# A change to a kernel

A Trainium2 kernel in Tile for eight cores. Each change is traced through the code before it is run; then its result is given, and at the end why.

## The inputs

From the reference program:

~~~python
kernel_name = 'mk_conv_attn_hybrid_d2_conv_nchw384_r2_3d1904'
~~~

The reference program's inputs, by name, type and shape, before any split over the cores:

~~~text
x: bfloat16 [16, 192, 32, 32]
L0_conv_ln_g: bfloat16 [192, 32, 32]
L0_conv_ln_b: bfloat16 [192, 32, 32]
L0_conv_wq_p: bfloat16 [8, 24, 24]
L0_conv_bq_p: bfloat16 [8, 24]
L0_conv_wq_d: bfloat16 [192, 1, 3, 3]
L0_conv_bq_d: bfloat16 [192]
L0_conv_wk_p: bfloat16 [8, 24, 24]
L0_conv_bk_p: bfloat16 [8, 24]
L0_conv_wk_d: bfloat16 [192, 1, 3, 3]
L0_conv_bk_d: bfloat16 [192]
L0_conv_wv_p: bfloat16 [8, 24, 24]
L0_conv_bv_p: bfloat16 [8, 24]
L0_conv_wv_d: bfloat16 [192, 1, 3, 3]
L0_conv_bv_d: bfloat16 [192]
L0_conv_alpha: bfloat16 [8]
L0_conv_w_f: bfloat16 [192, 192]
L0_conv_b_f: bfloat16 [192]
L1_attn_W_qkv: bfloat16 [576, 192]
L1_attn_W_proj: bfloat16 [192, 192]
L1_attn_b_proj: bfloat16 [192]
L1_ffn_gate_w: bfloat16 [192, 4]
L1_ffn_gate_b: bfloat16 [4]
L1_ffn_w1: bfloat16 [4, 192, 768]
L1_ffn_b1: bfloat16 [4, 768]
L1_ffn_w2: bfloat16 [4, 768, 192]
L1_ffn_b2: bfloat16 [4, 192]
~~~

## The kernel

This version passes the check below. Parts that the changes do not touch are left out, as marked.

~~~python
import numpy as np
import ml_dtypes
import concourse.bass as bass
import concourse.tile as tile
from concourse import mybir
from concourse.libnrt import PhysicalAddress
from concourse.kernels.custom_comms.operand import get_peer_info
F32 = mybir.dt.float32
BF = mybir.dt.bfloat16
ACT = mybir.ActivationFunctionType
OP = mybir.AluOpType
AX = mybir.AxisListType
NI = 2
THRESH = 6143.5
SC = 32 ** -0.5
ALL = ("core_a", "core_b", "hbm")
def input_shard_spec():
    return {"x": (ALL, None, None, None)}
def logical_to_pa(arm, rank):
    want = arm.logical - arm.logical % 8 + rank
    for pnc in range(8):
        pa = PhysicalAddress(arm.pa.node_id, arm.pa.rid, pnc)
        if pa.to_logical() == want:
            return pa
    raise AssertionError("rank not on this chip")
def kernel(tc, ins, outs):
    nc = tc.nc
    ins = {k: v[tuple(slice(None) for _ in v.shape)] for k, v in ins.items()}
    out = outs[0][:, :, :, :]
    V = nc.vector
    S = nc.scalar
    G = nc.gpsimd
    PE = nc.tensor
    pid = nc.sync.partition_id()
    scratch = nc.dram_tensor("gather_scratch", [16, 192, 1024], BF)
# ... lines 36 to 42 left out
    with st:
        const = st.enter_context(tc.sbuf_pool(name="const", bufs=1))
        work = st.enter_context(tc.sbuf_pool(name="work", bufs=2))
        small = st.enter_context(tc.sbuf_pool(name="small", bufs=2))
        st2 = ExitStack()
        persist = st.enter_context(tc.sbuf_pool(name="persist", bufs=1))
        xs1p = st.enter_context(tc.sbuf_pool(name="xs1p", bufs=1))
        setup = st2.enter_context(tc.sbuf_pool(name="setup", bufs=1))
        st.enter_context(tc.manual_schedule(engines={mybir.EngineType.PE, mybir.EngineType.Activation, mybir.EngineType.SP, mybir.EngineType.Pool}))
        ps = st.enter_context(tc.psum_pool(name="ps", bufs=4))
        ps2 = st.enter_context(tc.psum_pool(name="ps2", bufs=2))
        def pa(shape, dt=F32):
            t = ps.tile([128, 512], F32, tag="a", name="pa")
            return t
        xin = ins["x"]
        def cview(t):
            return t.rearrange("(k j p) a b -> k p j (a b)", j=4, k=2)
        eps = const.tile([128, 1], F32, name="eps")
        V.memset(eps[:], 1e-5)
        S.preload_act_table_set("natural_log_exp_and_others")
        xraw = [setup.tile([96, 2, 1024], BF, name=f"xraw{b}") for b in range(NI)]
        gsb = setup.tile([96, 2, 1024], BF, name="gsb")
        bsb = setup.tile([96, 2, 1024], BF, name="bsb")
        natw = setup.tile([96, 3, 2, 25], BF, name="natw")
        wdn = setup.tile([96, 3, 2, 9], BF, name="wdn")
        bdn = setup.tile([96, 3, 2], BF, name="bdn")
# ... lines 69 to 78 left out
        wqn = setup.tile([96, 6, 192], BF, name="wqn")
        nc.sync.dma_start(out=wqn[:], in_=ins["L1_attn_W_qkv"].rearrange("(h f) c -> f h c", f=96))
        wpn = setup.tile([96, 2, 192], BF, name="wpn")
        nc.sync.dma_start(out=wpn[:], in_=ins["L1_attn_W_proj"].rearrange("(j p) f -> p j f", p=96))
        wfn = setup.tile([96, 2, 8, 32], BF, name="wfn")
# ... lines 84 to 86 left out
        bpj = setup.tile([96, 2], BF, name="bpj")
        nc.sync.dma_start(out=bpj[:], in_=ins["L1_attn_b_proj"].rearrange("(j p) -> p j", p=96))
        bpr = setup.tile([97, 192], BF, name="bpr")
        nc.sync.dma_start(out=bpr[96:97, :], in_=ins["L1_attn_b_proj"].unsqueeze(0))
        alf = setup.tile([128, 8], BF, name="alf")
        nc.sync.dma_start(out=alf[:], in_=ins["L0_conv_alpha"].partition_broadcast(128))
        resw = const.tile([97, 2, 96], BF, name="resw")
# ... lines 94 to 96 left out
        ident = const.tile([128, 128], BF, name="ident")
        G.memset(ident[:], 1.0)
        G.affine_select(out=ident[:], in_=ident[:], pattern=[[-1, 128]], compare_op=OP.is_equal, fill=0.0, base=0, channel_multiplier=1)
        avg = const.tile([96, 96], F32, name="avg")
        V.memset(avg[:], 1.0 / 96.0)
        wqk = const.tile([128, 8, 3, 64], BF, name="wqk")
        wv = const.tile([128, 8, 3, 32], BF, name="wv")
        G.memset(wqk[:].bitcast(F32), 0.0)
        G.memset(wv[:].bitcast(F32), 0.0)
        wA = setup.tile([96, 3, 2, 9, 32], BF, name="wA")
# ... lines 107 to 109 left out
        for b in range(NI):
            xs.append((xs1p if b else setup).tile([128, 8, 34 * 32], BF, name=f"xs{b}"))
            xc.append(persist.tile([100, 2, 1024], BF, name=f"xc{b}"))
# ... lines 113 to 118 left out
        def image_ln_gen(b):
            st6 = small.tile([96, 4, 6], F32, name="st6")
            for k in range(4):
                V.bn_stats(out=st6[:, k, :], in_=xraw[b][:, k // 2, (k % 2) * 512:(k % 2) * 512 + 512])
            mv = small.tile([96, 2], F32, name="mv")
            V.bn_aggr(out=mv[:], in_=st6[:])
            me = small.tile([96, 2], F32, name="me")
            V.tensor_copy(me[:, 0:1], mv[:, 0:1])
            V.scalar_tensor_tensor(out=me[:, 1:2], in0=mv[:, 0:1], scalar=mv[:, 0:1], in1=mv[:, 1:2], op0=OP.mult, op1=OP.add)
            p = pa(None)
            PE.matmul(p[0:96, 0:2], lhsT=avg[:], rhs=me[:], start=True, stop=True)
            mg = small.tile([96, 2], F32, name="mg")
            V.tensor_copy(mg[:], p[0:96, 0:2])
            var = small.tile([96, 1], F32, name="var")
            V.scalar_tensor_tensor(out=var[:], in0=mg[:, 0:1], scalar=mg[:, 0:1], in1=mg[:, 1:2], op0=OP.mult, op1=OP.subtract)
            rs = small.tile([96, 1], F32, name="rs")
            S.activation(var[:], var[:], ACT.Ln, scale=-1.0, bias=eps[0:96])
            S.activation(rs[:], var[:], ACT.Exp, scale=-0.5)
            nm = small.tile([96, 1], F32, name="nm")
# ... lines 138 to 158 left out
        for w in (2, 0, 1):
# ... lines 160 to 162 left out
            p = ps.tile([128, 1024], BF, tag="a", name="p")
# ... lines 164 to 172 left out
        bmask = const.tile([128, 4, 32], F32, name="bmask")
# ... lines 174 to 177 left out
        ral = const.tile([128, 2], F32, name="ral")
        for j in range(4):
            V.reciprocal(ral[32 * j:32 * j + 32, :], alf[32 * j:32 * j + 32].rearrange("p (k j) -> p j k", j=4)[:, j])
        w1 = const.tile([97, 2, 4, 768], BF, name="w1")
# ... lines 182 to 184 left out
        w2 = const.tile([128, 4, 6, 192], BF, name="w2")
        nc.sync.dma_start(out=w2[:], in_=ins["L1_ffn_w2"].rearrange("e (k p) d -> p e k d", p=128))
        gw = const.tile([97, 2, 4], BF, name="gw")
        nc.sync.dma_start(out=gw[0:96], in_=ins["L1_ffn_gate_w"].rearrange("(j p) e -> p j e", p=96))
        nc.sync.dma_start(out=gw[96:97, 0], in_=ins["L1_ffn_gate_b"].unsqueeze(0))
        b2r = persist.tile([32, 192], BF, name="b2r")
        nc.sync.dma_start(out=b2r[:], in_=ins["L1_ffn_b2"].unsqueeze(0).to_broadcast([8, 4, 192]))
        b2b = const.tile([32, 8, 192], BF, name="b2b")
        G.affine_select(out=b2b[:], in_=b2r[:].unsqueeze(1).to_broadcast([32, 8, 192]), pattern=[[-4, 8], [0, 192]], compare_op=OP.is_ge, fill=0.0, base=0, channel_multiplier=1)
        G.affine_select(out=b2b[:], in_=b2b[:], pattern=[[4, 8], [0, 192]], compare_op=OP.is_ge, fill=0.0, base=3, channel_multiplier=-1)
        wfT = const.tile([128, 2, 192], BF, name="wfT")
        wT = const.tile([96, 2, 3, 6, 32], BF, name="wT")
        w2T = const.tile([97, 2, 192], BF, name="w2T")
        def weight_prep():
            for k in range(2):
                p = ps.tile([128, 1024], BF, tag="a", name="p")
# ... lines 201 to 204 left out
            for ch in range(2):
                p = ps.tile([128, 1024], BF, tag="a", name="p")
# ... lines 207 to 211 left out
            wpT = setup.tile([96, 2, 192], BF, name="wpT")
            p = ps.tile([128, 1024], BF, tag="a", name="p")
# ... lines 214 to 217 left out
            yield
            p = pa(None)
            for f in range(2):
                for m in range(2):
                    PE.matmul(p[0:96, f * 192:f * 192 + 192], lhsT=wpn[:, m, f * 96:f * 96 + 96], rhs=wpT[:, m, :], start=(m == 0), stop=(m == 1), skip_group_check=True)
            S.copy(w2T[0:96], p[0:96, 0:384].rearrange("p (m c) -> p m c", m=2))
            p = pa(None)
            for m in range(2):
                PE.matmul(p[96:97, 0:192], lhsT=bpj[:, m:m + 1], rhs=wpT[:, m, :], start=(m == 0), stop=(m == 1), skip_group_check=True)
            V.tensor_tensor(out=w2T[96:97, 0, :], in0=p[96:97, 0:192], in1=bpr[96:97, :], op=OP.add)
            yield
        RS = [const.tile([128, 8, 6], F32, name=f"rs{b}") for b in range(NI)]
        ones = const.tile([128, 1], F32, name="ones")
        V.memset(ones[:], 1.0)
        GE = [mybir.EngineType.PE, mybir.EngineType.Activation, mybir.EngineType.DVE, mybir.EngineType.Pool, mybir.EngineType.SP]
        osb = const.tile([96, NI, 2, 1024], BF, name="osb")
# ... lines 234 to 236 left out
        TT = [None, None]
        QKV = [None, None]
        AN = [None, None]
        UT = [work.tile([97, 2, 1024], BF, name=f"uT{b}", bufs=1) for b in range(NI)]
        AT = work.tile([97, 2, 1024], BF, name="aT", bufs=1)
        VA = [work.tile([128, 8, 6, 33], BF, name=f"va{b}", bufs=1) for b in range(NI)]
# ... lines 243 to 246 left out
        GATE = [None, None]
        def conv_gen(b):
            qk = work.tile([128, 8, 512], BF, name="qk", bufs=1)
            vs = work.tile([128, 2, 1024], BF, name="vs", bufs=2)
            conv[b] = (qk, vs)
            def v_part():
                for k in range(2):
                    for half in range(2):
                        p = pa(None)
                        for dy in range(3):
                            c = (16 * half + dy) * 32
                            for i in range(4):
                                PE.matmul(p[32 * i:32 * i + 32, :], lhsT=wv[:, 4 * k + i, dy, :], rhs=xs[b][:, 4 * k + i, c:c + 512],
                                          start=(dy == 0), stop=(dy == 2), skip_group_check=True)
                        (S.copy if half and not b else V.tensor_copy)(vs[:, k, half * 512:half * 512 + 512], p[:, :])
                        yield
            def qk_part():
                for tt in range(8):
                    p = pa(None)
                    for h in range(8):
                        ov = p[:, :].rearrange("p (w h d) -> p h w d", w=2, h=8)[:, h]
# ... lines 268 to 271 left out
                        if h == 3:
                            yield
                    (S.copy if tt % 2 and not b else V.tensor_copy)(qk[:, tt, :], p[:, :])
                    yield
            parts = (v_part, qk_part) if b == 0 else (qk_part, v_part)
            for part in parts:
                yield from part()
        def chan_attn_gen(b):
            qk, vs = conv[b]
            pl = pa(None)
            for k in range(2):
                for tt in range(8):
                    PE.matmul(pl[:, k * 128:k * 128 + 128], lhsT=qk[:, tt, 256 + k * 128:384 + k * 128], rhs=qk[:, tt, k * 128:k * 128 + 128],
                              start=(k == 0 and tt == 0), stop=(tt == 7), skip_group_check=True)
            lg = small.tile([128, 2, 128], F32, name="lg", bufs=1)
            for k in range(2):
                V.scalar_tensor_tensor(out=lg[:, k, :], in0=pl[:, k * 128:k * 128 + 128], scalar=ral[:, k:k + 1], in1=bmask[:].rearrange("p j d -> p (j d)"), op0=OP.mult, op1=OP.add)
            mx = small.tile([128, 2], F32, name="mx")
            V.tensor_reduce(out=mx[:], in_=lg[:], axis=AX.X, op=OP.max)
            V.tensor_scalar(out=mx[:], in0=mx[:], scalar1=-1.0, scalar2=None, op0=OP.mult)
            sm = small.tile([128, 2], F32, name="sm")
# ... lines 293 to 295 left out
            at = small.tile([128, 2, 128], BF, name="at", bufs=1)
            V.tensor_tensor(out=at[:], in0=lg[:], in1=sm[:].unsqueeze(2).to_broadcast([128, 2, 128]), op=OP.mult)
            yield
            p = ps.tile([128, 1024], BF, tag="a", name="p")
            for k in range(2):
                PE.transpose(p[:, k * 128:k * 128 + 128], at[:, k, :], ident[:])
            abd = small.tile([128, 2, 128], BF, name="abd", bufs=1)
            V.tensor_copy(abd[:], p[:, 0:256].rearrange("p (k c) -> p k c", k=2))
            yield
            pm = pa(None)
            for k in range(2):
                PE.matmul(pm[:, k * 192:k * 192 + 192], lhsT=abd[:, k, :], rhs=wfT[:, k, :], start=(k == 0), stop=True, skip_group_check=True)
            mt = small.tile([128, 2, 192], BF, name="mt")
            V.tensor_copy(mt[:], pm[:, 0:384].rearrange("p (k c) -> p k c", k=2))
            yield
            t1 = work.tile([128, 8, 192], F32, name="t1", bufs=2)
            t1s[b] = t1
            for tp in range(4):
                p = pa(None)
                for u in range(2):
                    c = (2 * tp + u) * 128
                    for k in range(2):
                        PE.matmul(p[:, u * 192 + k * 96:u * 192 + k * 96 + 96], lhsT=xc[b][0:97, k, c:c + 128], rhs=resw[:, k, :],
                                  start=(u == 0 and k == 0), stop=False, skip_group_check=True)
                    for k in range(2):
                        PE.matmul(p[:, u * 192:u * 192 + 192], lhsT=vs[:, k, c:c + 128], rhs=mt[:, k, :], start=False, stop=(k == 1), skip_group_check=True)
                (V.tensor_copy if b else S.copy)(t1[:, 2 * tp:2 * tp + 2, :], p[:, 0:384].rearrange("p (t c) -> p t c", t=2))
                yield
        def token_ln_gen(src, dst, split):
            tn = work.tile([128, 8, 192], BF, name="tn", bufs=1)
            for half in range(2):
                h0 = 4 * half
                s6 = small.tile([128, 4, 6], F32, name="s6")
                m2 = small.tile([128, 4, 2], F32, name="m2")
# ... lines 330 to 332 left out
                r8 = small.tile([128, 4], F32, name="r8")
                S.activation(r8[:], m2[:, :, 1], ACT.Ln, bias=eps[:])
                S.activation(r8[:], r8[:], ACT.Exp, scale=-0.5)
                n8 = small.tile([128, 4], F32, name="n8")
# ... lines 337 to 344 left out
        def to_channels(tn, dst, halves=(0, 1)):
            for half in halves:
                pp = ps.tile([128, 1024], BF, tag="a", name="p")
                for q in range(4):
                    for ch in range(2):
                        PE.transpose(pp[0:96, ch * 512 + q * 128:ch * 512 + q * 128 + 128], tn[:, half * 4 + q, ch * 96:ch * 96 + 96], ident[:])
                V.tensor_copy(dst[0:96, :, half * 512:half * 512 + 512], pp[0:96, :].rearrange("p (c t) -> p c t", c=2))
                yield
        def qkv_gen(b):
            tT = work.tile([97, 2, 1024], BF, name="tT", bufs=1)
            yield from token_ln_gen(t1s[b], tT, b == 0)
            qT = work.tile([128, 2, 1024], BF, name="qT", bufs=2)
            kT = work.tile([128, 2, 1024], BF, name="kT", bufs=2)
            va = VA[b]
            an = work.tile([128, 8, 192], BF, name=f"an{b}", bufs=1)
            AN[b] = an
            QKV[b] = (qT, kT, va)
            for g in range(2):
                for half in range(2):
                    for w, dst in ((0, kT), (1, qT)):
                        n = 128 if g == 0 else 64
                        p = pa(None)
                        for ch in range(2):
                            PE.matmul(p[0:n, :], lhsT=wT[:, ch, w, 4 * g:4 * g + n // 32, :], rhs=tT[0:96, ch, half * 512:half * 512 + 512], start=(ch == 0), stop=(ch == 1))
                        (S.copy if w and not b else V.tensor_copy)(dst[0:n, g, half * 512:half * 512 + 512], p[0:n, :])
                        yield
            for tp in range(4):
                p = pa(None)
                for u in range(2):
                    tt = 2 * tp + u
# ... lines 375 to 377 left out
                yield
        off = [sum(1024 - 128 * z for z in range(kt)) for kt in range(9)]
        PT = {}
        late = []
        def score_gen(b, pr):
            qT, kT, va = QKV[b]
            if not late:
                st2.close()
                late.append(st.enter_context(tc.sbuf_pool(name="late", bufs=1, reuse_waits="tile")))
            pT = late[0].tile([128, 2, off[8]], BF, name="pT", bufs=2)
            PT[b, pr] = pT
            for kt in range(8):
                L = 1024 - 128 * kt
                for q0 in range(0, L, 512):
                    n = min(512, L - q0)
                    p2 = ps2.tile([128, 2, 512], F32, tag="s", name="p2")
                    for u in range(2):
                        h = 2 * pr + u
                        g, i = h // 4, h % 4
                        PE.matmul(p2[:, u, 0:n], lhsT=kT[32 * i:32 * i + 32, g, kt * 128:kt * 128 + 128],
                                  rhs=qT[32 * i:32 * i + 32, g, kt * 128 + q0:kt * 128 + q0 + n], start=True, stop=True)
                    S.activation(pT[:, :, off[kt] + q0:off[kt] + q0 + n], p2[:, :, 0:n], ACT.Exp, scale=SC)
                    if q0 == 0:
                        dg = pT[:, :, off[kt]:off[kt] + 128]
                        G.affine_select(out=dg, in_=dg, pattern=[[0, 2], [1, 128]], compare_op=OP.is_ge, fill=0.0, base=0, channel_multiplier=-1)
                    yield
        def pv_gen(b, pr):
            qT, kT, va = QKV[b]
            pT = PT[b, pr]
            anv = AN[b][:].rearrange("p t (h d) -> p t h d", d=32)
            for qh in range(2):
                p = pa(None)
                pvw = p[:, 0:264].rearrange("p (t u d) -> p t u d", t=4, u=2)
                for q in range(4):
                    qt = 4 * qh + q
                    for u in range(2):
                        for kt in range(qt + 1):
                            o = off[kt] + (qt - kt) * 128
                            PE.matmul(pvw[:, q, u, :], lhsT=pT[:, u, o:o + 128], rhs=va[:, kt, 2 * pr + u, :],
                                      start=(q == 0 and u == 0 and kt == 0), stop=(kt == qt), skip_group_check=True)
                    if q < 3:
                        yield
                rsum = RS[b][:, 4 * qh:4 * qh + 4, 2 * pr:2 * pr + 2]
                V.reciprocal(rsum, pvw[:, :, :, 32])
                V.tensor_tensor(out=anv[:, 4 * qh:4 * qh + 4, 2 * pr:2 * pr + 2, :], in0=pvw[:, :, :, 0:32],
                                in1=rsum.unsqueeze(3).to_broadcast([128, 4, 2, 32]), op=OP.mult)
                yield
        def guard_gen(b):
            ok = small.tile([128, 8, 6], F32, name="ok", bufs=1)
            cnt = small.tile([128, 1], F32, name="cnt", bufs=1)
            V.tensor_scalar(out=ok[:], in0=RS[b][:], scalar1=1e-30, scalar2=None, op0=OP.is_ge)
            V.scalar_tensor_tensor(out=ok[:], in0=RS[b][:], scalar=1e30, in1=ok[:], op0=OP.is_le, op1=OP.mult)
            V.tensor_reduce(out=cnt[:], in_=ok[:].rearrange("p t h -> p (t h)"), axis=AX.X, op=OP.add)
            yield
            p = pa(None)
            PE.matmul(p[0:1, 0:1], lhsT=cnt[:], rhs=ones[:], start=True, stop=True)
            flag = small.tile([1, 1], mybir.dt.int32, name="flag", bufs=2)
            V.tensor_scalar(out=flag[:], in0=p[0:1, 0:1], scalar1=THRESH, scalar2=None, op0=OP.is_lt)
            yield
            fv = nc.values_load(flag[0:1, 0:1], engines=GE, min_val=0, max_val=1)
            with tc.If(fv > 0, preferred_fallthrough_block=False):
                exact_attention(b)
            yield
        def exact_attention(b):
            qT, kT, va = QKV[b]
            an = AN[b]
            pool = late[0].tile([128, off[8] * 2], BF, name="pT", bufs=2)
            wide = pool[:, 0:1920]
            row = pool[:, 1920:3968].bitcast(F32)
            prow = pool[:, 3968:4992]
            pcol = pool[:, 4992:6016]
            qb = pool[:, 6016:6272].rearrange("p (g c) -> p g c", g=2)
            G.memset(wide, 0.0)
            G.affine_select(out=wide, in_=wide, pattern=[[-1, 1920]], compare_op=OP.is_ge, fill=-3.0e38, base=896, channel_multiplier=1)
            rst = late[0].tile([128, 3], F32, name="rst", bufs=1)
            with tc.For_i(0, 8, 1) as qt:
                V.tensor_copy(qb[:, 0, :], qT[:, 0, bass.ds(qt * 128, 128)])
                V.tensor_copy(qb[0:64, 1, :], qT[0:64, 1, bass.ds(qt * 128, 128)])
                for h in range(6):
                    g, i = h // 4, h % 4
                    p2 = ps2.tile([128, 2, 512], F32, tag="s", name="p2")
                    for u in range(2):
                        PE.matmul(p2[:, u, :], lhsT=qb[32 * i:32 * i + 32, g, :], rhs=kT[32 * i:32 * i + 32, g, u * 512:u * 512 + 512], start=True, stop=True)
                    V.tensor_tensor(out=row, in0=p2[:].rearrange("p u n -> p (u n)"), in1=wide[:, bass.ds(896 - qt * 128, 1024)], op=OP.add)
                    V.tensor_reduce(out=rst[:, 0:1], in_=row, axis=AX.X, op=OP.max)
                    V.tensor_scalar(out=rst[:, 0:1], in0=rst[:, 0:1], scalar1=-SC, scalar2=None, op0=OP.mult)
                    S.activation(prow, row, ACT.Exp, scale=SC, bias=rst[:, 0:1], accum_out=rst[:, 1:2])
                    V.reciprocal(rst[:, 2:3], rst[:, 1:2])
                    pt = ps.tile([128, 1024], BF, tag="a", name="p")
                    for kt in range(8):
                        PE.transpose(pt[:, kt * 128:kt * 128 + 128], prow[:, kt * 128:kt * 128 + 128], ident[:])
                    V.tensor_copy(pcol, pt[:])
                    po = pa(None)
                    for kt in range(8):
                        PE.matmul(po[:, 0:32], lhsT=pcol[:, kt * 128:kt * 128 + 128], rhs=va[:, kt, h, 0:32], start=(kt == 0), stop=(kt == 7))
                    V.tensor_scalar(out=an[:, bass.ds(qt, 1), h * 32:h * 32 + 32].rearrange("p o d -> p (o d)"), in0=po[:, 0:32], scalar1=rst[:, 2:3], scalar2=None, op0=OP.mult)
        def proj_gen(b):
            t1 = t1s[b]
            aT = AT
            yield from to_channels(AN[b], aT)
            for tp in range(4):
                p = pa(None)
                for u in range(2):
                    tt = 2 * tp + u
                    for ch in range(2):
                        n = 97 if ch == 0 else 96
                        PE.matmul(p[:, u * 192:u * 192 + 192], lhsT=aT[0:n, ch, tt * 128:tt * 128 + 128], rhs=w2T[0:n, ch, :], start=(u == 0 and ch == 0), stop=(ch == 1), skip_group_check=True)
                V.tensor_tensor(out=t1[:, 2 * tp:2 * tp + 2, :], in0=p[:, 0:384].rearrange("p (t c) -> p t c", t=2), in1=t1[:, 2 * tp:2 * tp + 2, :], op=OP.add)
                yield
        def gate_gen(b):
            t2 = t1s[b]
            uT = UT[b]
            yield from token_ln_gen(t2, uT, False)
            pg = pa(None)
            for tt in range(8):
                for ch in range(2):
                    n = 97 if ch == 0 else 96
                    PE.matmul(pg[:, tt * 4:tt * 4 + 4], lhsT=uT[0:n, ch, tt * 128:tt * 128 + 128], rhs=gw[0:n, ch, :], start=(tt == 0 and ch == 0), stop=(ch == 1), skip_group_check=True)
            sc = small.tile([128, 8, 4], F32, name="sc")
            GATE[b] = sc
            gm = small.tile([128, 8], F32, name="gm")
            pgv = pg[:, 0:32].rearrange("p (t e) -> p t e", e=4)
            V.tensor_reduce(out=gm[:], in_=pgv, axis=AX.X, op=OP.max)
            V.tensor_tensor(out=sc[:], in0=pgv, in1=gm[:].unsqueeze(2).to_broadcast([128, 8, 4]), op=OP.subtract)
            S.activation(sc[:], sc[:], ACT.Exp)
            V.tensor_reduce(out=gm[:], in_=sc[:], axis=AX.X, op=OP.add)
            V.reciprocal(gm[:], gm[:])
            V.tensor_tensor(out=sc[:], in0=sc[:], in1=gm[:].unsqueeze(2).to_broadcast([128, 8, 4]), op=OP.mult)
            wn = small.tile([128, 8, 4], F32, name="wn")
            cm = small.tile([128, 8, 3], F32, name="cm")
            V.memset(wn[:], 0.0)
            for d in range(1, 4):
                m = 4 - d
                V.tensor_tensor(out=cm[:, :, 0:m], in0=sc[:, :, 0:m], in1=sc[:, :, d:4], op=OP.is_ge)
                V.tensor_tensor(out=wn[:, :, 0:m], in0=wn[:, :, 0:m], in1=cm[:, :, 0:m], op=OP.add)
                V.tensor_scalar(out=cm[:, :, 0:m], in0=cm[:, :, 0:m], scalar1=-1.0, scalar2=1.0, op0=OP.mult, op1=OP.add)
                V.tensor_tensor(out=wn[:, :, d:4], in0=wn[:, :, d:4], in1=cm[:, :, 0:m], op=OP.add)
            V.scalar_tensor_tensor(out=sc[:], in0=wn[:], scalar=1.5, in1=sc[:], op0=OP.is_gt, op1=OP.mult)
            V.tensor_reduce(out=gm[:], in_=sc[:], axis=AX.X, op=OP.add)
            V.tensor_scalar(out=gm[:], in0=gm[:], scalar1=1e-9, scalar2=None, op0=OP.add)
            V.reciprocal(gm[:], gm[:])
            V.tensor_tensor(out=sc[:], in0=sc[:], in1=gm[:].unsqueeze(2).to_broadcast([128, 8, 4]), op=OP.mult)
            scb = small.tile([128, 32], BF, name="scb")
            V.tensor_copy(scb[:], sc[:].rearrange("p t e -> p (t e)"))
            yield
        def bias_gen(b):
            t2 = t1s[b]
            scb = small.tile([128, 32], BF, name="scb")
            V.tensor_copy(scb[:], GATE[b][:].rearrange("p t e -> p (t e)"))
            pgt = ps.tile([128, 1024], BF, tag="a", name="p")
            PE.transpose(pgt[0:32, 0:128], scb[:], ident[:])
            gT = small.tile([32, 128], BF, name="gT")
            V.tensor_copy(gT[:], pgt[0:32, 0:128])
            yield
            for tp in range(4):
                p = pa(None)
                for u in range(2):
                    PE.matmul(p[:, u * 192:u * 192 + 192], lhsT=gT[:], rhs=b2b[:, 2 * tp + u, :], start=(u == 0), stop=True, skip_group_check=True)
                V.tensor_tensor(out=t2[:, 2 * tp:2 * tp + 2, :], in0=p[:, 0:384].rearrange("p (t c) -> p t c", t=2), in1=t2[:, 2 * tp:2 * tp + 2, :], op=OP.add)
                yield
        HT = {}
        YB = {}
        def w1_gen(b, half, e):
            hT = late[0].tile([128, 6, 512], BF, name="hT", bufs=3)
            HT[b, half, e] = hT
            uT = UT[b]
            for kp in range(3):
                p2 = ps2.tile([128, 2, 512], F32, tag="s", name="p2")
                for u in range(2):
                    k = 2 * kp + u
                    for ch in range(2):
                        n = 97 if ch == 0 else 96
                        PE.matmul(p2[:, u, :], lhsT=w1[0:n, ch, e, k * 128:k * 128 + 128], rhs=uT[0:n, ch, half * 512:half * 512 + 512], start=(ch == 0), stop=(ch == 1))
                S.activation(hT[:, 2 * kp:2 * kp + 2, :], p2[:], ACT.Gelu)
                yield
        def w2_gen(b, half, e):
# ... lines 554 to 556 left out
            if e == 0:
                YB[b, half] = late[0].tile([128, 4, 192], BF, name="yb", bufs=2)
            yb = YB[b, half]
            for qp in range(2):
                p = pa(None)
                for u in range(2):
                    q = 2 * qp + u
                    for k in range(6):
                        PE.matmul(p[:, u * 192:u * 192 + 192], lhsT=hT[:, k, q * 128:q * 128 + 128], rhs=w2[:, e, k, :], start=(u == 0 and k == 0), stop=(k == 5), skip_group_check=True)
                    if u == 0:
                        yield
# ... lines 568 to 573 left out
        def out_gen(b, half):
            yb = YB[b, half]
            pp = ps.tile([128, 1024], BF, tag="a", name="p")
            for q in range(4):
                for ch in range(2):
                    PE.transpose(pp[0:96, ch * 512 + q * 128:ch * 512 + q * 128 + 128], yb[:, q, ch * 96:ch * 96 + 96], ident[:])
            V.tensor_copy(osb[:, b, :, half * 512:half * 512 + 512], pp[0:96, :].rearrange("p (c t) -> p c t", c=2))
            gather(b, half * 512, 512)
            yield
        def gather(b, c0, n):
            for ch in range(2):
                nc.sync.dma_start(out=out[b, ch * 96:ch * 96 + 96].rearrange("c i j -> c (i j)")[:, c0:c0 + n], in_=osb[:, b, ch, c0:c0 + n])
            with tc.collective(replica_groups=[list(range(8))], shared_outs=[scratch[:]], sems=1, alternate_barrier_sems=True) as cc:
                for arm in tc.SwitchCoreId([mybir.EngineType.Pool]):
                    r = arm.logical % 8
                    if r != 0:
                        pa0 = logical_to_pa(arm, 0)
                        info = get_peer_info(arm.pa, pa0)
                        for ch in range(2):
                            cc.remote_dma(scratch[2 * r + b, ch * 96:ch * 96 + 96, c0:c0 + n], osb[:, b, ch, c0:c0 + n], remote_sem=cc.sems[0],
                                          pid=info.peer_pid, routing_id=info.peer_routing_id, dma_engine_mask=info.peer_dma_mask)
                    else:
# ... lines 596 to 598 left out
                        for rr in range(1, 8):
                            pr_ = logical_to_pa(arm, rr)
                            inc += 2 * bin(get_peer_info(pr_, arm.pa).peer_dma_mask).count("1")
                        cc.wait_inc(cc.sems[0], inc, acquire=[view])
                        ov = out[2:16].rearrange("(r b) c i j -> b r c (i j)", b=2)[b, :, :, c0:c0 + n]
                        nc.gpsimd.dma_start(out=ov, in_=view)
        clock = {"P": 16.0, "A": 18.0, "V": 19.0, "G": 22.0, "D": 16.0}
        table = ["E"]
        slots = {"a": [16.0] * 4, "s": [16.0] * 2}
        done = {}
        HOP = 0.06
        class Stream:
            def __init__(self, name, gen, specs, prio):
                self.name, self.gen, self.specs, self.prio = name, gen, specs, prio
                self.i = 0
                self.held = None
            def start(self):
                spec = self.specs[self.i]
                t = clock["P"] if spec.get("pe", 0) else 0.0
                for k in spec.get("needs", ()):
                    if k not in done:
                        return None
                    t = max(t, done[k])
                if spec.get("chain", True) and self.i and spec.get("after", True):
                    t = max(t, done[self.name, self.i - 1])
                if spec.get("acq"):
                    t = max(t, min(slots[spec["acq"]]))
                return t
            def emit(self):
                spec = self.specs[self.i]
                t = self.start()
                if spec.get("acq"):
                    pool = slots[spec["acq"]]
                    self.held = (pool, pool.index(min(pool)))
                    pool[self.held[1]] = 1e9
                if spec.get("pe", 0):
                    t += spec["pe"]
                    clock["P"] = t
                for eng, dur, *tab in spec.get("post", ()):
                    u = max(t + HOP, clock[eng])
                    if tab and tab[0] != table[0]:
                        table[0] = tab[0]
                        u += 1.3
                    t = u + dur
                    clock[eng] = t
                if spec.get("rel"):
                    pool, k = self.held
                    pool[k] = t
                done[self.name, self.i] = t
                self.i += 1
                if spec.get("key"):
                    done[spec["key"]] = t
                if next(self.gen, "end") == "end":
                    assert self.i >= len(self.specs), self.name
                if self.i == len(self.specs):
                    done[self.name] = t
                    assert next(self.gen, "end") == "end", self.name
        def plan(streams):
            while True:
                best = None
                for sm in streams:
                    if sm.i == len(sm.specs):
                        continue
                    t = sm.start()
                    if t is None:
                        continue
                    k = (max(t - clock["P"], 0.12), sm.prio)
                    if best is None or k < best[0]:
                        best = (k, sm)
                if best is None:
                    break
                LOG.append((best[1].name, best[1].i, best[1].start(), clock["P"]))
                best[1].emit()
                LOG[-1] += (clock["P"], done[best[1].name, best[1].i - 1])
            assert all(sm.i == len(sm.specs) for sm in streams), [(sm.name, sm.i) for sm in streams if sm.i < len(sm.specs)]
        def lazy(f, *a):
            yield from f(*a)
        streams = []
        LOG = []
        def add(name, gen, specs, prio):
            streams.append(Stream(name, gen, specs, prio))
        done["x0"] = 26.6
        add("ln1", image_ln_gen(1), [
            dict(pe=0.1, post=[("V", 2.6), ("A", 0.5, "E")], needs=["x0"]),
            dict(post=[("V", 1.7), ("D", 2.4), ("G", 1.0)]),
            dict(post=[("V", 1.7), ("D", 2.4), ("G", 1.0)], key="x1")], 0)
        add("wp", weight_prep(), [
            dict(pe=0.3, post=[("A", 0.5)], acq="a", rel=1), dict(pe=0.5, post=[("A", 1.1)], acq="a", rel=1),
            dict(pe=0.2, post=[("A", 0.4)], acq="a", rel=1), dict(pe=0.5, post=[("A", 0.6)], acq="a", rel=1)], 4)
        def att(b):
            o = 1 - b
            vq = [dict(pe=0.85, post=[("A" if not b and i % 2 else "V", 0.6)], acq="a", rel=1, after=False, needs=[f"x{b}"]) for i in range(4)]
            qq = []
            for i in range(8):
                qq.append(dict(pe=0.45, acq="a", after=False, needs=[f"x{b}"] + (["ca0a"] if b else [])))
                qq.append(dict(pe=0.45, rel=1, after=False, post=[("A" if not b and i % 2 else "V", 0.6)]))
            cv = vq + qq if b == 0 else qq + vq
            cv[-1]["key"] = f"conv{b}"
            add(f"cv{b}", conv_gen(b), cv, 0 if b == 0 else 5)
            add(f"ca{b}", lazy(chan_attn_gen, b), [
                dict(pe=1.0, post=[("V", 1.0), ("A", 0.8, "E"), ("V", 0.5)], acq="a", rel=1, key=f"ca{b}a", needs=[f"conv{b}"] + (["ca0"] if b else [])),
                dict(pe=0.15, post=[("V", 0.25)], acq="a", rel=1),
                dict(pe=0.3, post=[("V", 0.5)], acq="a", rel=1, needs=["wp"])]
                + [dict(pe=0.5, post=[("V" if b else "A", 0.5)], acq="a", rel=1, after=(i == 0), key=f"t1{b}{i}") for i in range(4)], 1 if b == 0 else 5)
            ln = []
            for h in range(2):
                ln.append(dict(post=[("V", 1.5), ("A", 0.4, "E"), ("V", 0.8 if b == 0 else 1.3)], after=False, needs=[f"t1{b}{2 * h + 1}"] + (["qkv0", "ga0"] if b else [])))
                ln.append(dict(pe=0.6, post=[("V", 0.6)], acq="a", rel=1, key=f"tT{b}{h}"))
            kq = []
            for g in range(2):
                for h in range(2):
                    for w in range(2):
                        kq.append(dict(pe=0.55, post=[("A" if w and not b else "V", 0.6)], acq="a", rel=1, after=False, key=f"kq{b}{g}{h}{w}", needs=[f"tT{b}{h}"]))
            vv = [dict(pe=0.45, post=[("V", 0.5)], acq="a", rel=1, after=False, key=f"va{b}{i}") for i in range(4)]
            add(f"qkv{b}", lazy(qkv_gen, b), ln + kq + vv, 1 if b == 0 else 5)
            prev2 = {(0, 0): [], (0, 1): [], (0, 2): ["pv00"], (1, 0): ["pv01"], (1, 1): ["pv02"], (1, 2): ["pv10"]}
            for pr in range(3):
                st_ = []
                kt_last = {}
                for kt in range(8):
                    L = 1024 - 128 * kt
                    for q0 in range(0, L, 512):
                        n = min(512, L - q0)
                        nd = [f"kq{b}{pr // 2}{h}{w}" for h in range(2) for w in range(2)] + ["wp", "cv0", "ca0"]
                        if kt == 0 and q0 == 0:
                            nd = nd + prev2[b, pr] + ([f"sc{b}{pr - 1}"] if pr else (["sc02"] if b else []))
                        kt_last[kt] = len(st_)
                        st_.append(dict(pe=0.1 + n / 1700.0, post=[("A", 0.19 + 2 * n / 1430.0, "E")], acq="s", rel=1, after=False, needs=nd))
                add(f"sc{b}{pr}", lazy(score_gen, b, pr), st_, 2)
                pv_ = []
                for qh in range(2):
                    for q in range(4):
                        kt = 4 * qh + q
                        d = dict(pe=0.03 * 2 * (kt + 1), after=False, needs=[(f"sc{b}{pr}", kt_last[kt]), f"va{b}{kt // 2}"] + ([f"pv{b}{pr - 1}"] if pr and kt == 0 else []))
                        if q == 0:
                            d["acq"] = "a"
                        if q == 3:
                            d["rel"] = 1
                            d["post"] = [("V", 0.6)]
                        pv_.append(d)
                add(f"pv{b}{pr}", lazy(pv_gen, b, pr), pv_, 4 if (b, pr) == (0, 0) else 6)
            add(f"gd{b}", lazy(guard_gen, b), [
                dict(post=[("V", 0.4)], needs=[f"pv{b}2"]), dict(pe=0.1, post=[("V", 0.2)], acq="a", rel=1), dict(pe=0.4, post=[("V", 0.1)], extra=1.5)], 3)
            pj = [dict(pe=0.45, post=[("V", 0.6)], acq="a", rel=1, needs=[f"gd{b}"], key=f"aT{b}0"), dict(pe=0.45, post=[("V", 0.6)], acq="a", rel=1, after=False, key=f"aT{b}1")]
            pj += [dict(pe=0.45, post=[("V", 0.5)], acq="a", rel=1, after=False, needs=[f"aT{b}{i // 2}"], key=f"t2{b}{i}") for i in range(4)]
            add(f"pj{b}", lazy(proj_gen, b), pj, 3)
            ga = []
            for h in range(2):
                ga.append(dict(post=[("V", 1.5), ("A", 0.4, "E"), ("V", 1.3)], after=False, needs=[f"t2{b}{2 * h + 1}"] + (["qkv1"] if b else [])))
                ga.append(dict(pe=0.6, post=[("V", 0.6)], acq="a", rel=1, key=f"uT{b}{h}"))
            ga.append(dict(pe=0.3, post=[("V", 0.3), ("A", 0.3, "E"), ("V", 2.5)], acq="a", rel=1))
            add(f"ga{b}", lazy(gate_gen, b), ga, 3)
            add(f"bi{b}", lazy(bias_gen, b), [dict(pe=0.1, post=[("V", 0.2)], acq="a", rel=1, needs=[f"ga{b}"])]
                + [dict(pe=0.2, post=[("V", 0.5)], acq="a", rel=1, after=(i == 0)) for i in range(4)], 7)
        att(0)
        att(1)
        units = [(b, h, e) for b in range(NI) for h in range(2) for e in range(4)]
        for n_, (b, h, e) in enumerate(units):
            nm = f"{b}{h}{e}"
            p1 = f"w1{units[n_ - 1][0]}{units[n_ - 1][1]}{units[n_ - 1][2]}" if n_ else None
            p2_ = f"w2{units[n_ - 1][0]}{units[n_ - 1][1]}{units[n_ - 1][2]}" if n_ else None
            w1n = [f"uT{b}{h}"] + ([p1] if p1 else ["sc12"]) + (["w2%d%d%d" % units[n_ - 3]] if n_ >= 3 else [])
            add(f"w1{nm}", lazy(w1_gen, b, h, e), [dict(pe=1.07, post=[("A", 0.92, "L")], acq="s", rel=1, after=False, needs=w1n) for _ in range(3)], 8)
            w2n = [f"w1{nm}", f"ga{b}", f"bi{b}"] + ([p2_] if p2_ else [])
            w2s = []
            for qp in range(2):
                w2s.append(dict(pe=0.6, acq="a", after=False, needs=w2n))
                w2s.append(dict(pe=0.6, rel=1, after=False, post=[("V", 0.6)]))
            add(f"w2{nm}", lazy(w2_gen, b, h, e), w2s, 9)
            if e == 3:
                add(f"ou{b}{h}", lazy(out_gen, b, h), [dict(pe=0.5, post=[("V", 0.6)], acq="a", rel=1, needs=[f"w2{nm}"])], 7)
        plan(streams)
        print("PLAN", clock)
        for x in LOG:
            print("LOG %s.%d start %.2f pe0 %.2f pe1 %.2f done %.2f" % x)
~~~

## The check

Each version is built for the chip and then run in the instruction-level simulator with its race detector on. The run must end, and the outputs must be finite and agree with the reference within bounds. A version can fail by a data race, a semaphore race, a deadlock, NaN or inf, wrong values, a read of memory that it has not written, or a refusal by the build. The simulator fills memory that was never written with NaN and refuses most reads of bytes that still belong to an earlier tile. Tile gives a tile its slot at its first write; tiles of one tag take their slots in the order in which the code first writes them, while other ready work may be reordered; a deadlock over slots is found when the kernel is built.

## Change 1, to the kernel above

~~~diff
--- before.py
+++ after.py
@@ -652,6 +652,7 @@
                     assert self.i >= len(self.specs), self.name
                 if self.i == len(self.specs):
                     done[self.name] = t
+                    done[self.name + "!"] = clock["P"]
                     assert next(self.gen, "end") == "end", self.name
         def plan(streams):
             while True:
@@ -702,7 +703,7 @@
                 + [dict(pe=0.5, post=[("V" if b else "A", 0.5)], acq="a", rel=1, after=(i == 0), key=f"t1{b}{i}") for i in range(4)], 1 if b == 0 else 5)
             ln = []
             for h in range(2):
-                ln.append(dict(post=[("V", 1.5), ("A", 0.4, "E"), ("V", 0.8 if b == 0 else 1.3)], after=False, needs=[f"t1{b}{2 * h + 1}"] + (["qkv0", "ga0"] if b else [])))
+                ln.append(dict(post=[("V", 1.5), ("A", 0.4, "E"), ("V", 0.8 if b == 0 else 1.3)], after=False, needs=[f"t1{b}{2 * h + 1}"] + ([("qkv0", 3)] if b else [])))
                 ln.append(dict(pe=0.6, post=[("V", 0.6)], acq="a", rel=1, key=f"tT{b}{h}"))
             kq = []
             for g in range(2):
@@ -711,7 +712,7 @@
                         kq.append(dict(pe=0.55, post=[("A" if w and not b else "V", 0.6)], acq="a", rel=1, after=False, key=f"kq{b}{g}{h}{w}", needs=[f"tT{b}{h}"]))
             vv = [dict(pe=0.45, post=[("V", 0.5)], acq="a", rel=1, after=False, key=f"va{b}{i}") for i in range(4)]
             add(f"qkv{b}", lazy(qkv_gen, b), ln + kq + vv, 1 if b == 0 else 5)
-            prev2 = {(0, 0): [], (0, 1): [], (0, 2): ["pv00"], (1, 0): ["pv01"], (1, 1): ["pv02"], (1, 2): ["pv10"]}
+            prev2 = {(0, 0): [], (0, 1): [], (0, 2): ["pv00!"], (1, 0): ["pv01!"], (1, 1): ["pv02!"], (1, 2): ["pv10!"]}
             for pr in range(3):
                 st_ = []
                 kt_last = {}
@@ -744,7 +745,7 @@
             add(f"pj{b}", lazy(proj_gen, b), pj, 3)
             ga = []
             for h in range(2):
-                ga.append(dict(post=[("V", 1.5), ("A", 0.4, "E"), ("V", 1.3)], after=False, needs=[f"t2{b}{2 * h + 1}"] + (["qkv1"] if b else [])))
+                ga.append(dict(post=[("V", 1.5), ("A", 0.4, "E"), ("V", 1.3)], after=False, needs=[f"t2{b}{2 * h + 1}", ("qkv1", 3)] + ([("ga0", 3)] if b else [])))
                 ga.append(dict(pe=0.6, post=[("V", 0.6)], acq="a", rel=1, key=f"uT{b}{h}"))
             ga.append(dict(pe=0.3, post=[("V", 0.3), ("A", 0.3, "E"), ("V", 2.5)], acq="a", rel=1))
             add(f"ga{b}", lazy(gate_gen, b), ga, 3)
@@ -757,7 +758,7 @@
             nm = f"{b}{h}{e}"
             p1 = f"w1{units[n_ - 1][0]}{units[n_ - 1][1]}{units[n_ - 1][2]}" if n_ else None
             p2_ = f"w2{units[n_ - 1][0]}{units[n_ - 1][1]}{units[n_ - 1][2]}" if n_ else None
-            w1n = [f"uT{b}{h}"] + ([p1] if p1 else ["sc12"]) + (["w2%d%d%d" % units[n_ - 3]] if n_ >= 3 else [])
+            w1n = [f"uT{b}{h}"] + ([p1] if p1 else ["sc12"]) + (["w2%d%d%d!" % units[n_ - 3]] if n_ >= 3 else [])
             add(f"w1{nm}", lazy(w1_gen, b, h, e), [dict(pe=1.07, post=[("A", 0.92, "L")], acq="s", rel=1, after=False, needs=w1n) for _ in range(3)], 8)
             w2n = [f"w1{nm}", f"ga{b}", f"bi{b}"] + ([p2_] if p2_ else [])
             w2s = []
~~~

### Trace

1. Hunks, in diff order.
- `emit` adds `done[self.name + "!"] = clock["P"]` at a stream's last spec. Only planner times are touched.
- `ln` for b=1 drops `"qkv0", "ga0"` and takes `("qkv0", 3)`. It touches the order of tags `tn`, `tT`, `s6`, `m2`, `r8`, `n8`.
- `prev2` uses the `!` keys; tag `pT`, bufs=2.
- `ga` needs `("qkv1", 3)` for both images, plus `("ga0", 3)` for b=1; tag `tn`, bufs=1.
- `w1n` uses `w2...!`; tag `hT`, bufs=3.

2. Do the new keys exist? `done[self.name, self.i] = t` is stored under the tuple before `self.i += 1`, so `("qkv0", 3)` appears when spec 3 is emitted. Spec 3 is the second `to_channels` half. `"pv00!"` is set when `self.i == len(self.specs)`, so every PE instruction of that stream has been written by then. Names match `add(f"pv{b}{pr}"...)` and `add(f"w2{nm}"...)`. Keys are sound.

3. Does the planner's graph have a cycle? qkv1 needs qkv0.3 and `t111`/`t113` from ca1; ca1 needs conv1, ca0 and wp. ga0 needs qkv1.3 and t2 from pj0, behind gd0 and pv02. ga1 needs ga0.3 and qkv1.3. Nothing in qkv1 needs ga0 now, so the graph has no cycle and the closing assert of `plan` can hold.

4. `tn`, one slot: the order is qkv0, qkv1, ga0, ga1. The visible readers are the transposes in `to_channels`, written by spec 3. Each new owner starts after spec 3 of the previous one. Part of `token_ln_gen` is left out; the specs show four steps for it. PE readers therefore precede the next owner's writes in program order.

5. `tT`, one slot, is the sharper case: `("qkv0", 3)` comes before the eight kq0 and four va0 matmul groups that read tT0. Could qkv1 put a PE wait on tT1 ahead of those readers? A remaining qkv0 spec has start max(clock, slot a), its `tT0h` needs already being below it. Specs qkv1.1, qkv1.3 and kq1 have at least that start, since they also acquire "a". The key is `(max(t - clock["P"], 0.12), sm.prio)`, with prio 1 for qkv0 and 5 for qkv1. Every remaining qkv0 spec therefore wins. Only qkv1.0, with no `pe` and no `acq`, can slip in, and it does not write `tT`. All readers of tT0 are written before tT1's first copy.

6. `pT`, two slots, also used by `exact_attention` through `name="pT"`. Formerly sc10 came after gd0 through qkv1 and ga0; now sc10 may come before gd0's If. Trace: 00 in A, 01 in B, 02 in A after `pv00!`, 10 in B after `pv01!`. gd0 needs `pv02`, so exact0 can take A. The danger is sc11 taking A first: exact0 would then wait for pv10 matmuls behind it on PE.
- sc11 needs sc10 whole. sc10 has 12 steps, with ACT time 12 × 0.19 + 2 × 4608/1430, about 8.7 us, limited by two "s" slots.
- pv02 costs about 2.16 us of PE and its scores end with sc02, before sc10 starts. gd0 then adds 0.4 + 0.1 + 0.2 + 0.4 and hops.
- Only va1 (4 × 0.45) visibly competes at prio 5. gd0.2 is thus planned well before sc11.

7. After exact0 in A, sc11 needs a slot while pv10 may be unfinished. If slots come from a free pool, exact0's release of A serves it, in program order before sc11. A fixed rotation would give B and wait on pv10. The stated allocation is from free slots, so A is available. sc12 then takes B after `pv10!`.

8. Inside the If, "a" and "s" tiles are claimed while streams may hold one. pv10 can hold one "a" slot across yields; cv1 is finished. Three "a" slots remain for `pt` and `po`, and "s" tiles are released within each score step.

9. `hT`: unit n writes after `w2` of unit n-3 is fully written; three slots. The printed use of `hT` is matmul operands on PE. Part of `w2_gen` is left out. Using PE time rather than the last DVE time changes planning only; semaphores still follow the tiles.

10. `AT`, one slot: pj1 needs gd1, behind pv12, while pj0 is ready soon after gd0 with equal prio, so pj0 stays ahead. `t1`, `qT`, `kT` and `vs` have two buffers for two images. `UT`, `VA` and `an` are per image. The early `st2.close()` keeps its needs `wp`, `cv0`, `ca0`.

11. Weighing: no arithmetic, operand or size changes; the only plausible failure is a slot deadlock at build. The riskiest new access is exact0's `pT` tile after pT10, closed by gd0's need of `pv02` and sc11's need of all of sc10. Next is tT1, closed by `prio` 1 against 5. A pass is forecast, with deadlock as the residual risk.

Verdict before the run: it passes the check (chance of passing: 74 in 100).

### Result

The version deadlocked.

~~~text
concourse.bass_interp.DeadlockException: Deadlock detected!
Tile pT_1861 (needed by I-1860, BassTileConditionalBlock from kernel.py::438) is waiting for a slot of tag 'pT' (without tag= or offset=, a tile's tag is its name) of pool 'late' (bufs=2); all of that tag's slots are held by pT_1622, pT_1836.
If the tiles on a line above must be live at the same time, raise bufs= for their tag or give some of them another tag.
Core 0, ins I-2049, InstMatmult from kernel.py::416 deadlocked waiting for instruction I-1860, BassTileConditionalBlock from kernel.py::438 to start in instruction I-2049
Core 0, ins I-2050, InstMatmult from kernel.py::416 deadlocked waiting for instruction I-2049, InstMatmult from kernel.py::416 to start in instruction I-2050
Core 0, ins I-2051, InstMatmult from kernel.py::416 deadlocked waiting for instruction I-2050, InstMatmult from kernel.py::416 to start in instruction I-2051
Core 0, ins I-2057, InstMatmult from kernel.py::416 deadlocked waiting for instruction I-2055, InstMatmult from /op
~~~

## Trying a fix

Step 6 named this danger but dismissed it. `pT_1861` is the tile of `exact_attention(0)`, inside conditional block I-1860. A deadlock needs both holders to have readers after the block. `pv02` is complete before `gd0`, so `pT_1622` and `pT_1836` must be the tiles of `sc10` and `sc11`. The matmuls I-2049 to I-2051 of line 416 are then `pv_gen` matmuls, queued on PE behind the block whose slot they must free; the message is cut after I-2057. After `sc10`, the changed entry `(1, 1): ["pv02!"]` admits `sc11` at the PE time of `pv02`, with prio 2, while `gd0` waits for its DVE time, two more DVE steps and prio 3. This repair puts the block before the first write of `sc11`. Adding "gd0!" there still lets `sc10` run ahead. `gd1` needs `pv12`, the last reader, so it needs no such edge.

~~~diff
--- before.py
+++ after.py
@@ -713,5 +713,5 @@
             vv = [dict(pe=0.45, post=[("V", 0.5)], acq="a", rel=1, after=False, key=f"va{b}{i}") for i in range(4)]
             add(f"qkv{b}", lazy(qkv_gen, b), ln + kq + vv, 1 if b == 0 else 5)
-            prev2 = {(0, 0): [], (0, 1): [], (0, 2): ["pv00!"], (1, 0): ["pv01!"], (1, 1): ["pv02!"], (1, 2): ["pv10!"]}
+            prev2 = {(0, 0): [], (0, 1): [], (0, 2): ["pv00!"], (1, 0): ["pv01!"], (1, 1): ["pv02!", "gd0!"], (1, 2): ["pv10!"]}
             for pr in range(3):
                 st_ = []
~~~

At the block at most `sc10` still holds a `pT` slot, so `exact_attention(0)` gets the other one and gives it back before `sc11` writes. `sc12` still follows `pv10!`. The edge adds no cycle, because `gd0` depends on `pv02` only, and no space. The residual risks are a slot choice that makes `sc11` wait for the slot of `sc10`, and another slot deadlock, perhaps over tags `tT` or `a`, that this one hid. A pass is likely. Chance of passing: 80 in 100.

The patched version deadlocked.

~~~text
concourse.bass_interp.DeadlockException: Deadlock detected!
Tile p_1879 (needed by I-1850, BassTileConditionalBlock from kernel.py::438) is waiting for a slot of tag 'a' of pool 'ps' (bufs=4); only 1 of that tag's slots is held (by pa_1813), but this control-flow block can't start until as many are free as its body uses.
If the tiles on a line above must be live at the same time, raise bufs= for their tag or give some of them another tag.
Core 0, ins I-2041, InstMatmult from kernel.py::397 deadlocked waiting for instruction I-2012, InstMatmult from kernel.py::460 to start in instruction I-2041
Core 0, ins I-2041, InstMatmult from kernel.py::397 deadlocked waiting for instruction I-1850, BassTileConditionalBlock from kernel.py::438 to start in instruction I-2041
[cut]
~~~

### A second try, on top of the first

The `pT` fault is gone and one it hid now shows. Block I-1850 needs as many slots of tag `a` free as its body uses, and `pa_1813` holds one of 4. The body asks for `pt` and `po` in six heads, so likely all 4. The patch altered the plan only where `sc11` was chosen; by then `sc10` was written, hence conv 1 too, so `pa_1813` is the `pv10` tile kept across the yields of `pv_gen`. Its remaining matmuls follow the block on PE; the printed lines name a score matmul of line 397 behind the body's I-2012; the rest is cut. Dropping "ga0" from `ln` set this off. The block must come when no stream keeps an `a` tile. Only the block's spec has `extra`, and a kept slot is marked 1e9, so a test in `start` covers `gd0` and `gd1`, against `pv_gen`, `qk_part` and `w2_gen`.

~~~diff
--- before.py
+++ after.py
@@ -615,4 +615,6 @@
             def start(self):
                 spec = self.specs[self.i]
+                if spec.get("extra") and max(slots["a"]) > 1e8:
+                    return None
                 t = clock["P"] if spec.get("pe", 0) else 0.0
                 for k in spec.get("needs", ()):
~~~

Every printed reader of an `a` tile is now written before the block, so its four slots can drain; `s` tiles never span a yield. The planner cannot starve: an open `pv10` half needs only `sc10` and `va1` steps, and an open conv or `w2` pair needs nothing from the guard. `gd0!` still keeps `sc11` behind. No space is added. What remains is a further slot conflict in the new order, or one in lines left out. Chance of passing: 82 in 100.

The patched version passed the check.

The run confirms that both edits together pass the simulator. The first edit alone deadlocked, and the second was not run alone. They cure both faults. Given up are `sc11` ahead of the first block, and any block while an `a` slot is kept open. The second try calls it only likely that the body takes all 4 slots, but the message settles it: one slot of 4 was held, and the three free ones were fewer than the body uses. The test on `gd1` was not shown to be needed. No other place needs mending.

## Why change 1 failed

A conditional block is one unit in the written order of PE, so no slot that its body needs may be held by a tile whose remaining readers are written behind it. The printed code and the messages decide this.

Before the change, image 1's layer norm needed `"qkv0", "ga0"`. ga0 follows pj0, which follows gd0, so every image 1 score, and every probability matmul on it, came after the first If. With `("qkv0", 3)` no need of sc10 or sc11 involves gd0.

The second run adds a rule of count: the block cannot start until as many slots of a tag are free as its body uses for the tiles taken inside it, however few are held. The same lost need had kept pv10's accumulator behind the first block. The two-step tiles of `cv1` at gd0, and those of image 0's `w2` streams at gd1, never had an explicit need against the block; only the planned order kept them closed there. The other conv and `w2` tiles are ordered by needs: gd1 follows `cv1` through pv12, and each `w2` stream follows its own image's guard through `ga`.

On a chip. The build stops while the instructions are being ordered, so no program exists and nothing reaches a chip.

The trace in hindsight. Step 6 named the danger, "sc11 taking A first", and dismissed it by timing: "gd0.2 is thus planned well before sc11". It assumed pv02 ends early. pv02 has prio 6, scores have 2, and qkv1 has 5, so its 2.16 us of PE gives way whenever one of those is ready.

"Only va1 (4 × 0.45) visibly competes" is false. sc10 needs only the `g` = 0 keys, so four more `kq` steps of 0.55 can remain. These eight evacuations can put 4 × 0.6 + 4 × 0.5 = 4.4 us on `V`, where gd0 must queue. The 8.7 us and 1.1 us sums did not put gd0 ahead of sc11.

Step 11's closure is wrong too: `needs=[f"pv{b}2"]` says nothing about sc11, and sc11's need of sc10 says nothing about gd0. Step 7 started from the same false order.

Step 8 saw that pv10 can hold one "a" slot, but took the three left as enough for `pt` and `po`. It did not count what the whole body uses over its six heads. The second run refused the block with one slot held. The patched version lets the block come only when the planner shows no "a" slot kept open.

To carry over. When a planner dependency is relaxed, check each tile taken inside a conditional block: in the written order, users of its tag must not hold, with readers behind the block, any slot that the whole body needs. Count the body's slots for every tag. An explicit need, or a test of the slots kept open as in the second edit, guarantees that order; estimated times and priorities may happen to give it but do not guarantee it.
